# A change to a kernel

A Trainium2 kernel in raw Bass. Each change is traced through the code before it is run; then its result is given, and at the end why.

## The inputs

From the reference program:

~~~python
kernel_name = 'mk_early_fusion_d1_tok_img1024_r4_a8685e'
~~~

The reference program's inputs, by name, type and shape:

~~~text
x: float32 [8, 256, 64, 2]
txt: float32 [8, 512, 256]
L0_tok_log_dt: float32 [256]
L0_tok_inv_A_real: float32 [256, 64]
L0_tok_A_imag: float32 [256, 64]
L0_tok_B_ri: float32 [256, 64, 2]
L0_attn_Wq: float32 [256, 1024]
L0_attn_Wk: float32 [256, 256]
L0_attn_Wv: float32 [256, 256]
L0_attn_Wo: float32 [1024, 256]
L0_ffn_Wr: float32 [256, 8]
L0_ffn_br: float32 [8]
L0_ffn_W1: float32 [8, 256, 512]
L0_ffn_b1: float32 [8, 512]
L0_ffn_W2: float32 [8, 512, 256]
L0_ffn_b2: float32 [8, 256]
~~~

## The kernel

This version passes the check below. Parts that the changes do not touch are left out, as marked.

~~~python
import math
from contextlib import ExitStack
import numpy as np
import concourse.bass as bass
from concourse import mybir
P = 128
NB, SEQ, D = 8, 768, 256
IMG, TXT = 256, 512
NS = 64
HEADS, KV, DH = 16, 4, 64
GH = HEADS // KV
TT = SEQ // P
IT = IMG // P
KC = D // P
TOK = NB * SEQ
NE, FF, TOPK = 8, 512, 2
FC = FF // P
EPS = 1e-5
LOADED = (5 * KC + 2) * 16
NIT = NB * KV
# ... lines 21 to 27 stand in the diff
U32 = mybir.dt.uint32
ALU = mybir.AluOpType
ACT = mybir.ActivationFunctionType
AX = mybir.AxisListType
def hold(eng, sem, value):
    eng.wait_ge(sem, value)
    eng.nop(nofuse=True)
class Tally:
    def __init__(self, eng, sem, base=0):
        self.eng, self.sem, self.base, self.n = eng, sem, base, 0
# ... lines 38 to 41 left out
    def link(self, ins):
        self.eng.wait_ge(self.sem, self.base + self.mark(ins))
def vandermonde(nc, sem, io, ident, img_d, acc2_d, wq, wk, wv, wr, br, loaded):
    AN, BN = 4, 64
    GM = NB * AN
    HH = IMG // P
# ... lines 48 to 51 left out
    with ExitStack() as ctx:
        def sb(name, shape, dt=F32):
            return ctx.enter_context(nc.sbuf_tensor(name, shape, dt))
# ... lines 55 to 58 left out
        ex = [sb(f"ex{n}", [P, HH]) for n in range(6)]
        exi = sb("exi", [P, HH], I32)
# ... lines 61 to 74 left out
        ps = ctx.enter_context(nc.psum_tensor("ps_v", [P, 8, 512], F32))
# ... lines 76 to 80 left out
        zero = sb("v_zero", [P, SEQ // P * D])
        zero_ready, zeroed = sem("v_zero_ready"), sem("v_zeroed")
        id_ready, known, sq_ready = sem("v_id_ready"), sem("v_known"), sem("v_sq_ready")
        with nc.Block() as block:
            @block.sync
            def _(sp):
                sp.dma_start(logdt[:], io["log_dt"].rearrange("(a p) -> p a", p=P), allow_slow_non_contiguous=True).then_inc(loaded_a, 16)
                sp.dma_start(inva[:], io["inv_A_real"].rearrange("(a p) n -> p a n", p=P)).then_inc(loaded_a, 16)
                sp.dma_start(aim[:], io["A_imag"].rearrange("(a p) n -> p a n", p=P)).then_inc(loaded_a, 16)
                sp.dma_start(bri[:], io["B_ri"].rearrange("(a p) n r -> p a n r", p=P)).then_inc(loaded_a, 16)
                for c in range(NB):
                    sp.dma_start(cnat[:, c], io["x"][c].rearrange("(a p) n r -> p a n r", p=P)).then_inc(loaded_c, 16)
                for c in range(KC):
                    rows = slice(P * c, P * c + P)
                    sp.dma_start(wv[:, c], io["Wv"][rows]).then_inc(loaded, 16)
                    for h in range(2):
                        half = slice(DH // 2 * h, DH // 2 * (h + 1))
                        for w, name in ((wk, "Wk"), (wq, "Wq")):
                            sp.dma_start(w[:, c, h].rearrange("p (x d) -> p x d", d=DH // 2),
                                         io[name][rows].rearrange("p (x d) -> p x d", d=DH)[:, :, half]).then_inc(loaded, 16)
                sp.dma_start(wr[:], io["Wr"].rearrange("(k p) n -> p k n", p=P)).then_inc(loaded, 16)
                sp.dma_start(br[:], io["br"].unsqueeze(0).to_broadcast([P, NE])).then_inc(loaded, 16)
                out = img_d.rearrange("c (q j) (a b) -> j a c q b", j=4, a=AN)
                for hh in range(HH):
                    sp.wait_ge(bank_out, 4 * (hh + 1))
                    for j in range(4):
                        for a in range(AN):
                            row = AN * NB * j + NB * a
                            sp.dma_start(out[j, a][:, hh * 32:hh * 32 + 32, :], kt[row:row + NB, hh * 32:hh * 32 + 32, :]).then_inc(stored, 16)
# ... lines 110 to 112 left out
            def _(pool):
                pool.memset(ident[:], 0.0).then_inc(id_ready, 1)
                pool.wait_ge(id_ready, 1)
                pool.affine_select(out=ident[:], in_=ident[:], compare_op=ALU.not_equal, fill=1.0, base=0,
                                   pattern=[[-1, P]], channel_multiplier=1).then_inc(id_ready, 1)
# ... lines 118 to 120 left out
                for b in range(NB):
                    pool.dma_start(acc2_d[SEQ * b:SEQ * b + SEQ, :].rearrange("(p t) d -> p (t d)", p=P), zero[:]).then_inc(zeroed, 16)
                pool.wait_ge(zeroed, 16 * NB)
# ... lines 124 to 140 left out
            def _(pe):
                pe.wait_ge(id_ready, 2)
                pe.wait_ge(loaded_c, 16 * NB)
                for q in range(4):
                    for k in range(4):
                        c, r = (4 * q + k) // 2, k % 2
                        last = pe.transpose(ps[:, 1 + q, P * k:P * k + P], cnat[:, c].rearrange("p a n r -> p (a n) r")[:, :, r], ident[:])
                    last.then_inc(tr_c, 1)
                pe.wait_ge(nat_ready, 1)
                b2v = b2[:].rearrange("p a n r -> p (a n) r")
                for k, src in enumerate((zre[:], zim[:], b2v[:, :, 0], b2v[:, :, 1])):
                    last = pe.transpose(ps[:, 0, P * k:P * k + P], src, ident[:])
                last.then_inc(tr_z, 1)
                for q in range(8):
# ... lines 155 to 159 left out
                    for k in range(8):
                        for j in range(4):
                            h = 4 * (8 * (q % 4) + k) + j
                            for n, (g, w) in enumerate(((gre, wre), (gim, wim))):
                                last = pe.matmul(ps[GM * j:GM * j + GM, q, BN * k:BN * k + BN],
                                                 g[lo:lo + NS, h].rearrange("p a c -> p (a c)"),
                                                 w[lo:lo + NS, h, 0:BN], start=(n == 0), stop=(n == 1))
                    last.then_inc(bank_full, 1)
            @block.vector
            def _(v):
# ... lines 170 to 172 left out
                x, tk, kf, r, p, s = (e[:] for e in ex)
# ... lines 174 to 209 left out
                def cmul(ore, oim, ar, ai, br, bi):
                    n = ore.shape[2]
                    t1, t2, t3, t4 = (tm[k][:, 0:P * n].rearrange("p (h n) -> p h n", n=n) for k in range(4))
                    mark(v.tensor_tensor(t1, ar, br, ALU.mult))
# ... lines 214 to 224 left out
                for stage, k in enumerate(SQUARE):
                    v.nop().then_inc(known, 1)
# ... lines 227 to 239 left out
                for q in range(4):
# ... lines 241 to 244 left out
                    br, bi = (b[:, heads].unsqueeze(3).to_broadcast(shape) for b in (bare, baim))
# ... lines 246 to 252 left out
def attention(nc, sem, io, ident, img_d, oT_d, wq, wk, wv, loaded):
    STEPS = GH * TT
    HALF = SEQ // 2
    QD = 32
    NQ, NJ = P // QD, SEQ // QD
    HALFSTEPS = STEPS // 2
    RING = 4
    HH = DH // 2
# ... lines 261 to 278 left out
    LINKS = 6
    NORMS = 2 * TT + 15
    Q_MOVES, K_MOVES, V_MOVES = 4 * GH, 4, NQ * NQ
    with ExitStack() as ctx:
        def sb(name, shape, dt=F32):
            return ctx.enter_context(nc.sbuf_tensor(name, shape, dt))
# ... lines 285 to 287 left out
        xT = sb("a_xT", [P, KC, SEQ])
# ... lines 289 to 301 left out
        S = ctx.enter_context(nc.psum_tensor("ps_s", [P, 2, 2, 512], F32))
        O = ctx.enter_context(nc.psum_tensor("ps_o", [P, NQ, 512], F32))
        table_in, x_in, norm_dve, norm_ready = sem("a_table_in"), sem("a_x_in"), sem("a_norm_dve"), sem("a_norm_ready")
        x_done, x_out, v_in, set_ready = (sem(f"a_{n}") for n in ("x_done", "x_out", "v_in", "set_ready"))
        part = {"q": sem("a_q_part"), "k": sem("a_k_part")}
        q_in, k_in = ([sem(f"a_{n}_in{q}") for q in range(2)] for n in "qk")
# ... lines 308 to 310 left out
        def wait(eng, s, value):
            if not isinstance(value, int) or value > 0:
                eng.wait_ge(s, value)
# ... lines 314 to 316 left out
        def loop(eng, iteration, drain):
            for b in range(NB):
                for g in range(KV):
                    iteration(b, g)
            if drain:
                drain()
# ... lines 323 to 350 left out
        def rotate(eng, job, c, number, scratch, made, free):
            done, base = part[job], number * LINKS
# ... lines 353 to 356 left out
            eng.wait_ge(x_out, made)
            for n, (a, f) in enumerate(((lower, cos), (upper, sin), (upper, cos), (lower, sin))):
                eng.tensor_tensor(scratch[n], a, f, ALU.mult).then_inc(done, 1)
            eng.wait_ge(done, base + 4)
            if free:
                eng.wait_ge(*free)
            eng.tensor_tensor(out[:, 0, tok], scratch[0], scratch[1], ALU.subtract).then_inc(done, 1)
            eng.tensor_tensor(out[:, 1, tok], scratch[2], scratch[3], ALU.add).then_inc(done, 1)
            eng.wait_ge(done, base + LINKS)
        with nc.Block() as block:
            @block.sync
            def _(sp):
                def load(b):
                    sp.dma_start(x[:, 0:IT, :], img_d[b].rearrange("(t p) d -> p t d", p=P)).then_inc(x_in, 16)
                    sp.dma_start(x[:, IT:TT, :], io["txt"][b].rearrange("(t p) d -> p t d", p=P)).then_inc(x_in, 16)
# ... lines 372 to 389 left out
                def move_inv(i):
# ... lines 391 to 395 left out
                    for c in range(2):
                        sp.dma_start(invrow[DH * c:DH * c + DH].rearrange("p h t q s -> p (h t q s)"),
                                     inv_d[HALFSTEPS * c:HALFSTEPS * c + HALFSTEPS].rearrange("n q s -> (n q s)").unsqueeze(0).to_broadcast([DH, HALFSTEPS * P])).then_inc(inv_in, 16)
                def store(i):
                    hold(sp, o_done, i + 1)
                    sp.dma_start(oT_d[i], o[:].rearrange("p h t q s -> p h (t q s)")).then_inc(o_stored, 16)
# ... lines 402 to 427 left out
                sp.dma_start(table[:], io["rotary"]).then_inc(table_in, 16)
# ... lines 429 to 431 left out
                loop(sp, iteration, drain)
            @block.tensor
            def _(pe):
                def project(X, job, c, h, xn, g):
                    if job == "n":
                        for m in range(4):
                            k, t = (4 * c + m) // TT, (4 * c + m) % TT
                            last = pe.transpose(X[:, P * m:P * m + P], x[:, t, P * k:P * k + P], ident[:])
                    elif job == "v":
                        for t in range(2):
                            tok = slice(P * (2 * c + t), P * (2 * c + t) + P)
                            for k in range(KC):
                                last = pe.matmul(X[:, KV * DH * t:KV * DH * (t + 1)], xn[:, k, tok], wv[:, k, :], start=(k == 0), stop=(k == KC - 1))
                    else:
                        for k in range(KC):
                            w = wq[:, k, h, P * g:P * g + P] if job == "q" else wk[:, k, h, :]
                            last = pe.matmul(X[:, 0:HALF], w, xn[:, k, HALF * c:HALF * c + HALF], start=(k == 0), stop=(k == KC - 1))
                    last.then_inc(x_done, 1)
                def scores(b, g, s):
# ... lines 451 to 456 left out
                    for r in range(2):
                        rows = slice(DH * r, DH * r + DH)
                        last = pe.matmul(S[:, s % 2, r, 0:HALF], qT[rows, par, 2 * hp + c, P * t:P * t + P], kT[rows, par, :], start=True, stop=True)
                    last.then_inc(scores_ready, 1)
                def values(par, j):
                    for c in range(2):
                        for q in range(NQ):
                            rows = slice(QD * q, QD * q + QD)
                            last = pe.matmul(O[DH * c:DH * c + DH, q, 0:HALF], vrep[rows, j % NQ, j // NQ, :], keys(par, c, j, rows),
                                             start=(j == 0), stop=(j == NJ - 1))
                    last.then_inc(pv_done, 1)
# ... lines 468 to 475 left out
                def iteration(b, g):
                    i = b * KV + g
                    for s in range(STEPS):
# ... lines 479 to 481 left out
                        for n, (job, c, h) in jobs_at(b, g, s):
# ... lines 483 to 487 left out
                            project(O[:, n % NQ], job, c, h, xT, (g + 2) % KV)
# ... lines 489 to 493 left out
                for n, (job, c, h) in enumerate(FIRST):
                    wait(pe, x_out, len(N_JOBS) if n == len(N_JOBS) else n - NQ + 1)
                    project(O[:, n % NQ], job, c, h, xT, 0 if n < FIRST_AT["q1"] else 1)
                pe.wait_ge(x_out, FIRST_AT["q1"])
                loop(pe, iteration, drain)
            @block.scalar
            def _(act):
                def evacuate(X, n, job, c, h, free):
# ... lines 502 to 504 left out
                    if job == "n":
                        out = act.activation(xT[:].rearrange("p c s -> p (c s)")[:, 4 * P * c:4 * P * (c + 1)], X, ACT.Copy)
# ... lines 507 to 513 left out
                def exps(i, par, s):
                    act.wait_ge(max_ready, i * STEPS + s + 1)
                    wait(act, t_ready, i * STEPS + s - RING + 1)
                    act.activation(prob[:, s % RING, :].rearrange("p (r k) -> p r k", r=2), S[:, s % 2, :, 0:HALF], ACT.Exp,
                                   bias=nmax[:, s % RING:s % RING + 1], scale=1.0,
# ... lines 519 to 556 left out
                loop(act, iteration, drain)
            @block.gpsimd
            def _(pool):
                scratch = [prod[:, n, :] for n in range(4)]
                def normalise(n):
                    hold(pool, norm_dve, n * NORMS + NORMS)
                    for t in range(TT):
                        last = pool.tensor_scalar(x[:, t, :], x[:, t, :], mv[:, t, 0:1], y[:, t:t + 1], ALU.subtract, ALU.mult)
                    last.then_inc(norm_ready, 1)
# ... lines 566 to 586 left out
                loop(pool, iteration, lambda: scale_o(NIT - 1))
            @block.vector
            def _(v):
                def stats(n, at):
# ... lines 591 to 598 left out
                    if at == 0:
                        v.wait_ge(x_in, n * 32 + 32)
# ... lines 601 to 605 left out
                    elif at == 2:
                        v.wait_ge(norm_dve, k.base + k.n)
                        for t in range(TT):
                            k.mark(v.bn_aggr(mv[:, t, :], st[:, t, :]))
                        v.wait_ge(norm_dve, k.base + k.n)
                        link(v.tensor_scalar(ve[:], mv[:, :, 1], EPS, None, ALU.add))
                    elif at == 3:
                        link(v.tensor_scalar(y[:].bitcast(I32), ve[:].bitcast(I32), 1, None, ALU.arith_shift_right))
                        link(v.tensor_scalar(y[:].bitcast(I32), y[:].bitcast(I32), -1.0, float(0x5f3759df), ALU.mult, ALU.add))
# ... lines 615 to 617 left out
                def maxima(i, s):
                    v.wait_ge(scores_ready, i * STEPS + s + 1)
                    v.tensor_reduce(nmax[:, s % RING:s % RING + 1], S[:, s % 2, :, 0:HALF], AX.XY, ALU.max, negate=True).then_inc(max_ready, 1)
                def turn(i, par, s):
# ... lines 622 to 624 left out
                    v.transpose(turned(par, s), prob[:, s % RING, :]).then_inc(t_ready, 1)
# ... lines 626 to 644 left out
                v.memset(inv[:], 1.0).then_inc(set_ready, 1)
                v.wait_ge(set_ready, 1)
                v.wait_ge(table_in, 16)
                flat = probT[:].rearrange("p a b q -> p (a b q)")
# ... lines 649 to 655 stand in the diff
            return ctx.enter_context(nc.sbuf_tensor(name, shape, dt))
        below, ones = sb("r_below", [P, P]), sb("r_ones", [P, P])
        eight = sb("r_eight", [P, NE])
# ... lines 659 to 665 stand in the diff
        hot = sb("r_hot", [P, TOPK, TT, NE])
        mask, off, slot = sb("r_mask", [P, TT, NE]), sb("r_off", [P, TT, NE]), sb("r_slot", [P, TT, NE])
        pick = sb("r_pick", [P, TOPK, TT, NE])
# ... lines 669 to 676 stand in the diff
        L = ctx.enter_context(nc.psum_tensor("ps_rl", [P, 512], F32))
        C = ctx.enter_context(nc.psum_tensor("ps_rc", [P, 2, TT, NE], F32))
        const, wo_in = sem("r_const"), sem("r_wo_in")
# ... lines 680 to 692 stand in the diff
            iteration(0, 0)
            with eng.Fori(0, (NB - 2) // 2) as k:
                iteration(k * 2 + 1, 1)
                iteration(k * 2 + 2, 0)
            iteration(NB - 1, 1)
            drain()
        first = lambda b: isinstance(b, int) and b == 0
        with nc.Block() as block:
            @block.sync
            def _(sp):
# ... lines 703 to 708 stand in the diff
                        for g in range(KV):
                            sp.dma_start(oT[:, q, g, :, tok], oT_b[b][:, g, :, tok]).then_inc(oT_in[2 * q + half], 16)
                assert NE == NB
                load(0, 0)
                for b in range(NB):
                    if b + 1 < NB:
                        sp.wait_ge(oT_free, b * TT + 3)
                        load(b + 1, (b + 1) % 2)
                    sp.dma_start(b1[:, b], io["b1"][b].rearrange("(c p) -> p c", p=P), allow_slow_non_contiguous=True).then_inc(weights_in, 16)
                    sp.dma_start(w2[:, b], io["W2"][b].rearrange("(c p) f -> p c f", p=P)).then_inc(weights_in, 16)
                    sp.dma_start(b2[:, b], io["b2"][b].unsqueeze(0).to_broadcast([P, D])).then_inc(weights_in, 16)
                sp.wait_ge(weights_in, 3 * NE * 16)
# ... lines 721 to 729 stand in the diff
            def _(pool):
                pool.memset(ones[:], 1.0).then_inc(const, 1)
                pool.wait_ge(const, 1)
                pool.affine_select(out=below[:], in_=ones[:], compare_op=ALU.is_gt, fill=0.0, base=0,
                                   pattern=[[1, P]], channel_multiplier=-1).then_inc(const, 1)
                pool.iota(eight[:], [[1, NE]], base=0, channel_multiplier=0, allow_small_or_imprecise_dtypes=True).then_inc(const, 1)
# ... lines 736 to 756 stand in the diff
                    pe.wait_ge(oT_in[2 * q + t // 3], (b >> 1) * (KV * 16) + KV * 16)
                    pe.wait_ge(h1_ready, b * TT + t + 1)
                    for c in range(KV * 2):
                        last = pe.matmul(A[:, t % 3, 0:D], oT[:, q, c // 2, c % 2, P * t:P * t + P], wo[:, c, :], start=(c == 0), stop=(c == KV * 2 - 1))
                    last.then_inc(oT_free, 1)
                def turn(b, q):
                    pe.wait_ge(xn_ready, b + 1)
                    for n in range(3):
                        for m in range(4):
                            c, t = (4 * n + m) // TT, (4 * n + m) % TT
                            last = pe.transpose(XT[:, n, P * m:P * m + P], xn[:, q, t, P * c:P * c + P], ident[:])
                        last.then_inc(tr_done, 1)
                def logits(b):
                    pe.wait_ge(xT_ready, b * 3 + 3)
                    pe.wait_ge(mask_ready, b + 1)
                    for t in range(TT):
                        for c in range(KC):
                            last = pe.matmul(L[:, NE * t:NE * t + NE], xT[:, c, P * t:P * t + P], wr[:, c, :], start=(c == 0), stop=(c == KC - 1))
                    last.then_inc(lg_done, 1)
# ... lines 776 to 794 left out
                pe.wait_ge(const, 4)
                pe.wait_ge(wo_in, 16)
                loop(iteration, drain, pe)
            @block.scalar
            def _(act):
                def root(b):
                    act.wait_ge(var_ready, b + 1)
                    act.activation(sd[:], ve[:], ACT.Sqrt).then_inc(sd_ready, 1)
                def turned(b):
# ... lines 804 to 812 stand in the diff
                def load(b, q):
                    act.dma_start(h1[:, b, 0:IT, :], img_d[b].rearrange("(t p) d -> p t d", p=P)).then_inc(h_in[q], 16)
# ... lines 815 to 831 stand in the diff
                def add(b, q, t):
                    if t == 0:
                        v.wait_ge(h_in[q], (b >> 1) * 32 + 32)
                    if t < TT:
                        v.wait_ge(oT_free, b * TT + t + 4)
                        v.tensor_tensor(h1[:, b, t, :], A[:, t % 3, 0:D], h1[:, b, t, :], ALU.add).then_inc(h1_ready, 1)
                    if t > 0:
                        hold(v, h1_ready, b * TT + t + 3)
                        v.bn_stats(st[:, t - 1, :], h1[:, b, t - 1, :]).then_inc(norm_dve, 1)
                def norm(b, q):
                    k = Tally(v, norm_dve, b * NORM)
                    k.n = TT
                    hold(v, norm_dve, k.base + k.n)
                    for t in range(TT):
                        k.mark(v.bn_aggr(mv[:, t, :], st[:, t, :]))
                    v.wait_ge(norm_dve, k.base + k.n)
# ... lines 848 to 854 left out
                    v.tensor_tensor(rstd[:], y[:], y2[:], ALU.mult).then_inc(rstd_ready, 1)
                    v.wait_ge(rstd_ready, b + 1)
                    v.wait_ge(xn_free, b + 1)
                    for t in range(TT):
                        last = v.tensor_scalar(xn[:, q, t, 0:D], h1[:, b, t, :], mv[:, t, 0:1], rstd[:, t:t + 1], ALU.subtract, ALU.mult)
                    last.then_inc(xn_ready, 1)
                def choose(b):
                    k = Tally(v, pick_dve, b * PICK)
                    v.wait_ge(lg_done, b + 1)
                    k.mark(v.tensor_tensor(lg[:], L[:, 0:TT * NE].rearrange("p (t e) -> p t e", e=NE), br[:].unsqueeze(1).to_broadcast([P, TT, NE]), ALU.add))
                    hold(v, pick_dve, k.base + k.n)
                    for t in range(TT):
                        k.mark(v.max(m8[:, t, :], lg[:, t, :]))
                    hold(v, pick_dve, k.base + k.n)
                    for t in range(TT):
                        k.mark(v.max_index(i8[:, t, :], m8[:, t, :], lg[:, t, :]))
                    v.wait_ge(pick_dve, k.base + k.n)
                    k.link(v.tensor_copy(top[:], i8[:, :, 0:TOPK]))
                    for e in range(TOPK):
                        k.mark(v.tensor_tensor(hot[:, e], eight[:].unsqueeze(1).to_broadcast([P, TT, NE]),
                                               top[:, :, e:e + 1].to_broadcast([P, TT, NE]), ALU.is_equal))
                    v.wait_ge(pick_dve, k.base + k.n)
                    assert k.n == PICK
                    v.tensor_tensor(mask[:], hot[:, 0], hot[:, 1], ALU.add).then_inc(mask_ready, 1)
                    v.tensor_tensor(dl[:], m8[:, :, 1], m8[:, :, 0], ALU.subtract).then_inc(gap_ready, 1)
                def place(b, q):
                    k = Tally(v, place_dve, b * PLACE)
# ... lines 882 to 891 stand in the diff
                        out = off[:, t + 1, :] if t < TT - 1 else run[:]
                        k.link(v.tensor_tensor(out, off[:, t, :], C[:, 1, t, :], ALU.add))
                    k.link(v.tensor_tensor(slot[:], off[:], C[:, 0], ALU.add))
                    for e in range(TOPK):
                        k.mark(v.tensor_tensor(pick[:, e], hot[:, e], slot[:], ALU.mult))
                    v.wait_ge(place_dve, k.base + k.n)
                    k.mark(v.tensor_reduce(posf[:], pick[:], AX.X, ALU.add))
                    v.wait_ge(place_dve, k.base + k.n)
                    assert k.n == PLACE, k.n
                    v.tensor_copy(idx[:, q], posf[:]).then_inc(idx_ready, 1)
# ... lines 902 to 909 left out
                def drain():
                    choose(NB - 1)
                    place(NB - 1, 1)
                    tile_table(v, sb, table_dve, run, base, tile_no, exp_i, src_i, tail_i, held_by).then_inc(table_ready, 1)
# ... lines 914 to 920 stand in the diff
def tile_table(v, sb, dve, run, base, j, exp_i, src_i, tail_i, held_by):
    n, cnt, end = sb("t_n", [P, NE]), sb("t_cnt", [P, NE]), sb("t_end", [P, NE])
    ni = sb("t_ni", [P, NE], I32)
    last = sb("t_last", [P, 1])
    jr, e, start, ind = (sb(f"t_{x}", [P, NT]) for x in ("jr", "e", "start", "ind"))
    k = Tally(v, dve)
    link, mark = k.link, k.mark
    mark(v.tensor_copy(tail_i[:], run[:]))
    mark(v.memset(e[:], 0.0))
    mark(v.memset(start[:], 0.0))
    link(v.tensor_tensor(n[:], run[:], base[:], ALU.subtract))
# ... lines 932 to 937 left out
    link(v.tensor_scalar(last[:], end[:, NE - 1:NE], -1.0, None, ALU.add))
    link(v.tensor_scalar(jr[:], j[:], last[:], None, ALU.min))
# ... lines 940 to 943 left out
    link(v.tensor_tensor(start[:], jr[:], start[:], ALU.subtract))
    link(v.tensor_scalar(start[:], start[:], float(P), None, ALU.mult))
    mark(v.tensor_copy(exp_i[:], e[:]))
# ... lines 947 to 959 stand in the diff
        hT, y = sb("e_hT", [P, 2, FF]), sb("e_y", [P, RING, D])
# ... lines 961 to 967 stand in the diff
        gate_dve, gate_ready, bias_ready = sem("e_gate_dve"), sem("e_gate_ready"), sem("e_bias_ready")
# ... lines 969 to 982 stand in the diff
            return table[0:1, bass.ds(j, 1)]
        with nc.Block() as block:
            @block.sync
# ... lines 986 to 1006 stand in the diff
                    q = n % 2
                    pe.wait_ge(x_in[n], (j >> 2) * 16 + 16)
                    wait(pe, xT_ready, j - 1)
                    for c in range(KC):
                        last = pe.transpose(X[:, q, P * c:P * c + P], x[:, n, P * c:P * c + P], ident[:])
                    last.then_inc(xt_done, 1)
                def up(j, n):
                    q = n % 2
                    pe.wait_ge(w1_in[n], (j >> 2) * 16 + 16)
                    pe.wait_ge(xT_ready, j + 1)
                    wait(pe, hT_ready, j - 1)
                    for f in range(FC):
                        for c in range(KC):
                            last = pe.matmul(H[:, q, P * f:P * f + P], w1[:, n, c, P * f:P * f + P], xT[:, q, P * c:P * c + P], start=(c == 0), stop=(c == KC - 1))
                    last.then_inc(h_done, 1)
                def down(j, q, ex):
                    pe.wait_ge(hT_ready, j + 1)
                    wait(pe, y_ready, j - 1)
                    for c in range(FC):
                        last = pe.matmul(Y[:, q, 0:D], hT[:, q, P * c:P * c + P], w2[:, bass.ds(ex, 1), c, :], start=(c == 0), stop=(c == FC - 1))
                    last.then_inc(y_done, 1)
                def expert(j):
                    return pe.value_load(at(exp_i, j), min_val=0, max_val=NE - 1)
                def tile(j, n):
                    q = n % 2
                    if more(j, 1):
                        turn_x(j + 1, (n + 1) % RING)
                    up(j, n)
                    if not (isinstance(j, int) and j == 0):
                        down(j - 1, 1 - q, expert(j - 1))
                turn_x(0, 0)
                loop(pe, tile)
                down(NT - 1, 1, expert(NT - 1))
            @block.scalar
            def _(act):
                def copy_x(j, q):
                    act.wait_ge(xt_done, j + 1)
                    wait(act, h_done, j - 1)
                    act.activation(xT[:, q, :], X[:, q, 0:D], ACT.Copy).then_inc(xT_ready, 1)
                def relu_h(j, n):
# ... lines 1047 to 1050 left out
                    for f in range(FC):
                        last = act.activation(hT[:, q, P * f:P * f + P], H[:, q, P * f:P * f + P], ACT.Relu, bias=b1_now[:, n, f:f + 1], scale=1.0)
                    last.then_inc(hT_ready, 1)
                def tile(j, n):
                    q = n % 2
                    if more(j, 1):
                        copy_x(j + 1, 1 - q)
                    relu_h(j, n)
                copy_x(0, 0)
# ... lines 1060 to 1072 stand in the diff
            @block.vector
            def _(v):
                def bias_h(j, n):
                    ex = v.value_load(at(exp_i, j), min_val=0, max_val=NE - 1)
                    wait(v, hT_ready, j - RING + 1)
                    v.tensor_copy(b1_now[:, n, :], b1[:, bass.ds(ex, 1), :].rearrange("p o f -> p (o f)")).then_inc(b1_ready, 1)
                def bias_y(j, n):
                    q = n % 2
                    ex = v.value_load(at(exp_i, j), min_val=0, max_val=NE - 1)
                    v.wait_ge(y_done, j + 1)
# ... lines 1083 to 1103 stand in the diff
    io = dict(x=x, txt=txt, log_dt=log_dt, inv_A_real=inv_A_real, A_imag=A_imag, B_ri=B_ri, Wo=Wo, Wr=Wr, br=br,
              W1=W1, b1=b1, W2=W2, b2=b2, rotary=rotary, Wq=Wq, Wk=Wk, Wv=Wv)
    img_d = nc.dram_tensor("img_d", (NB, IMG, D), F32, kind="Internal").ap()
# ... lines 1107 to 1113 stand in the diff
        def sem(name):
            return ctx.enter_context(nc.semaphore(name))
        ident = sb("ident", [P, P])
        wr, br = sb("wr", [P, KC, NE]), sb("br", [P, NE])
        with ExitStack() as held:
# ... lines 1119 to 1122 left out
            vandermonde(nc, sem, io, ident, img_d, acc2_d, wq, wk, wv, wr, br, loaded)
            attention(nc, sem, io, ident, img_d, oT_d, wq, wk, wv, loaded)
        wo = sb("wo", [P, KV * 2, D])
        h1 = sb("h1", [P, NB, TT, D])
        run, base = sb("run", [P, NE]), sb("base", [P, NE])
        exp_i, src_i = sb("exp_i", [P, NT], I32), sb("src_i", [P, NT], I32)
        tail_i, held_by = sb("tail_i", [P, NE], I32), sb("held_by", [P, NT])
        with ExitStack() as held:
# ... lines 1131 to 1138 stand in the diff
            def rows(d, b):
                return d[SEQ * b:SEQ * b + SEQ, :].rearrange("(p t) d -> p (t d)", p=P)
            def place(b):
                return out[b].rearrange("(p t) d -> p (t d)", p=P)
            @block.sync
            def _(sp):
                for b in range(NB):
                    sp.dma_start(place(b), rows(acc_d, b)).then_inc(copied[b], 16)
            @block.gpsimd
            def _(pool):
                for b in range(NB):
                    pool.wait_ge(copied[b], 16)
                    pool.dma_start(place(b), rows(acc2_d, b), accum_op=ALU.add, max_dma_last_dim=6144).then_inc(summed, 16)
                pool.wait_ge(summed, 16 * NB)
def rotary_tables():
    f = np.float32
    inv_freq = (f(1.0) / f(10000.0) ** (np.arange(0, DH, 2, dtype=f) / f(DH))).astype(f)
    angle = inv_freq[:, None] * np.arange(SEQ, dtype=f)[None, :]
# ... lines 1157 to 1160 left out
def kernel(**inputs):
# ... lines 1162 to 1167 left out
    for name, a in [(n, inputs[n]) for n in _INS] + [("rotary", rotary_tables())]:
        a = _np.ascontiguousarray(a)
        arrays[f"in_{name}_dram"] = a
        args.append(nc.dram_tensor(f"in_{name}_dram", a.shape, _mybir.dt.from_np(a.dtype), kind="ExternalInput").ap())
    args.append(nc.dram_tensor("out_0_dram", (NB, SEQ, D), F32, kind="ExternalOutput").ap())
# ... lines 1173 to 1175 left out
~~~

## The check

Each version is built for the chip and then run in the instruction-level simulator with its race detector on. The run must end, and the outputs must be finite and agree with the reference within bounds. A version can fail by a data race, a semaphore race, a deadlock, NaN or inf, wrong values, a read of memory that it has not written, or a refusal by the build. The simulator fills memory that was never written with NaN and refuses most reads of bytes that still belong to an earlier tile. The race detector takes semaphore waits and drains, with what follows from them, as order. Queue order serves between TensorE's matmuls and transposes, except in the row-tile case below; on another engine it does not order a compute instruction's write after an earlier compute instruction's read, whatever the distance. It also counts as data races, when nothing orders them, two engines on one PSUM bank and 32-partition quadrant, reads included; two matmuls from different row tiles of one tiling mode into one bank and quadrant; and two Pool instructions in which different Q7 cores both read or both write the same 16 partitions, the cores being counted from each operand's start partition. A wait on an engine's compute instruction covers its earlier compute instructions. Most reads of SBUF or PSUM bytes last written under another tensor's name are refused, padding included.

## Change 1, to the kernel above

~~~diff
--- before.py
+++ after.py
@@ -21,7 +21,7 @@
 STRIDE = TOK + P
 SLOTS = NE * STRIDE
 NT = TOK * TOPK // P + NE
-DX = D + 8
+MX = 8
 F32 = mybir.dt.float32
 F32R = mybir.dt.float32r
 I32 = mybir.dt.int32
@@ -649,7 +649,7 @@
                 for c in range(2):
                     rotate(v, "k", c, c, [flat[:, HALF * n:HALF * n + HALF] for n in range(4)], FIRST_AT["k"] + 2 * c + 2, None)
                 loop(v, iteration, drain)
-def route(nc, sem, io, ident, img_d, oT_d, xs_d, acc_d, h1, run, base, exp_i, src_i, tail_i, held_by, wo, wr, br, weights, weights_in):
+def route(nc, sem, io, ident, img_d, oT_d, xn_d, meta_d, acc_d, h1, run, base, exp_i, src_i, tail_i, held_by, wo, wr, br, weights, weights_in):
     w2, b1, b2 = weights
     with ExitStack() as ctx:
         def sb(name, shape, dt=F32):
@@ -659,7 +659,7 @@
         oT = sb("r_oT", [P, 2, KV, 2, SEQ])
         st, mv = sb("r_st", [P, TT, 6]), sb("r_mv", [P, TT, 2])
         ve, sd, y, y2, rstd = (sb(f"r_s{n}", [P, TT]) for n in range(5))
-        xn = sb("r_xn", [P, 2, TT, DX])
+        xn, meta = sb("r_xn", [P, 2, TT, D]), sb("r_meta", [P, 2, TT, MX])
         xT = sb("r_xT", [P, KC, SEQ])
         lg, m8, i8 = sb("r_lg", [P, TT, NE]), sb("r_m8", [P, TT, 8]), sb("r_i8", [P, TT, 8], U32)
         top = sb("r_top", [P, TT, TOPK])
@@ -669,8 +669,8 @@
         posf = sb("r_posf", [P, TOPK, TT])
         idx = sb("r_idx", [P, 2, TOPK, TT], U32)
         gr = sb("r_gr", [P, TT])
-        tile_no, pads = sb("r_tile_no", [P, NT]), sb("r_pads", [P, DX])
-        tok_i = sb("r_tok_i", [P, NB, TT], I32)
+        tile_no, pads = sb("r_tile_no", [P, NT]), sb("r_pads", [P, MX])
+        tok_i, blank = sb("r_tok_i", [P, NB, TT], I32), sb("r_blank", [P, D])
         dl, ex, den = (sb(f"r_g{n}", [P, TT]) for n in range(3))
         A = ctx.enter_context(nc.psum_tensor("ps_ra", [P, 3, 512], F32))
         XT = ctx.enter_context(nc.psum_tensor("ps_rx", [P, 3, 512], F32))
@@ -680,13 +680,14 @@
         h_in = [sem(f"r_h_in{q}") for q in range(2)]
         oT_in = [sem(f"r_oT_in{q}") for q in range(4)]
         oT_free, h1_ready, var_ready, sd_ready, xn_ready = (sem(f"r_{n}") for n in ("oT_free", "h1_ready", "var_ready", "sd_ready", "xn_ready"))
-        rstd_ready, run_ready, xn_free = sem("r_rstd_ready"), sem("r_run_ready"), sem("r_xn_free")
+        rstd_ready, run_ready, xn_free, meta_free = sem("r_rstd_ready"), sem("r_run_ready"), sem("r_xn_free"), sem("r_meta_free")
         tr_done, xT_ready, lg_done = sem("r_tr_done"), sem("r_xT_ready"), sem("r_lg_done")
         mask_ready, count_done, gap_ready, ex_ready, idx_ready = (sem(f"r_{n}") for n in ("mask_ready", "count_done", "gap_ready", "ex_ready", "idx_ready"))
         table_dve, table_ready, zeroed = (sem(f"r_{n}") for n in ("table_dve", "table_ready", "zeroed"))
         h_stored = sem("r_h_stored")
         norm_dve, pick_dve, place_dve = sem("r_norm_dve"), sem("r_pick_dve"), sem("r_place_dve")
         scattered = [sem(f"r_scattered{q}") for q in range(2)]
+        xn_stored, pads_stored = [sem(f"r_xn_stored{q}") for q in range(2)], sem("r_pads_stored")
         TURN_AT, LOGITS_AT = 2, 3
         NORM, PICK, PLACE = 2 * TT + 4, 2 * TT + 4, TT + 7
         def loop(iteration, drain, eng):
@@ -703,6 +704,8 @@
                 oT_b = oT_d.rearrange("(b g) p h s -> b p g h s", g=KV)
                 sp.dma_start(wo[:], io["Wo"].rearrange("(k p) n -> p k n", p=P)).then_inc(wo_in, 16)
                 sp.nop().then_inc(oT_free, 3)
+                sp.wait_ge(const, 9)
+                sp.dma_start(xn_d[TOK:TOK + P, :], blank[:]).then_inc(pads_stored, 16)
                 def load(b, q):
                     for half in range(2):
                         tok = slice(SEQ // 2 * half, SEQ // 2 * (half + 1))
@@ -721,9 +724,12 @@
                 sp.wait_ge(table_ready, 1)
                 for x in range(NE):
                     row = sp.value_load(tail_i[0:1, x:x + 1], min_val=x * STRIDE, max_val=x * STRIDE + TOK)
-                    sp.dma_start(xs_d[bass.ds(row, P), :], pads[:]).then_inc(zeroed, 16)
+                    sp.dma_start(meta_d[bass.ds(row, P), :], pads[:]).then_inc(zeroed, 16)
                 sp.wait_ge(zeroed, 16 * NE)
                 sp.wait_ge(h_stored, 16 * NB)
+                sp.wait_ge(pads_stored, 16)
+                for q in range(2):
+                    sp.wait_ge(xn_stored[q], 16 * (NB // 2))
                 for q in range(2):
                     sp.wait_ge(scattered[q], NB // 2 * TT * TOPK * 16)
             @block.gpsimd
@@ -736,21 +742,23 @@
                 pool.iota(base[:], [[STRIDE, NE]], base=0, channel_multiplier=0, allow_small_or_imprecise_dtypes=True).then_inc(const, 1)
                 pool.iota(tile_no[:], [[1, NT]], base=0, channel_multiplier=0, allow_small_or_imprecise_dtypes=True).then_inc(const, 1)
                 pool.memset(pads[:], 0.0).then_inc(const, 1)
-                pool.memset(xn[:, :, :, D + 5:DX], 0.0).then_inc(const, 1)
+                pool.memset(meta[:, :, :, 5:MX], 0.0).then_inc(const, 1)
                 pool.iota(tok_i[:], [[SEQ, NB], [P, TT]], base=0, channel_multiplier=1).then_inc(const, 1)
+                pool.memset(blank[:], 0.0).then_inc(const, 1)
                 pool.wait_ge(const, 6)
-                pool.memset(pads[:, D + 1:D + 1 + TOPK], -2.0).then_inc(const, 1)
-                pool.iota(pads[:, D:D + 1].bitcast(I32), [[0, 1]], base=TOK, channel_multiplier=1).then_inc(const, 1)
+                pool.memset(pads[:, 1:1 + TOPK], -2.0).then_inc(const, 1)
+                pool.iota(pads[:, 0:1].bitcast(I32), [[0, 1]], base=TOK, channel_multiplier=1).then_inc(const, 1)
                 pool.nop().then_inc(xn_free, 2)
+                pool.nop().then_inc(meta_free, 2)
                 with pool.Fori(0, NB // 2) as k:
                     for q in range(2):
                         hold(pool, idx_ready, k * 2 + q + 2)
                         for t in range(TT):
                             for e in range(TOPK):
-                                pool.indirect_dma_start(out=xs_d, out_offset=bass.IndirectOffsetOnAxis(ap=idx[:, q, e, t:t + 1], axis=0),
-                                                        in_=xn[:, q, t, :], in_offset=None).then_inc(scattered[q], 16)
+                                pool.indirect_dma_start(out=meta_d, out_offset=bass.IndirectOffsetOnAxis(ap=idx[:, q, e, t:t + 1], axis=0),
+                                                        in_=meta[:, q, t, :], in_offset=None).then_inc(scattered[q], 16)
                         pool.wait_ge(scattered[q], k * (TT * TOPK * 16) + TT * TOPK * 16)
-                        pool.nop().then_inc(xn_free, 1)
+                        pool.nop().then_inc(meta_free, 1)
             @block.tensor
             def _(pe):
                 def project(b, q, t):
@@ -804,9 +812,14 @@
                     for n in range(3):
                         act.wait_ge(tr_done, b * 3 + n + 1)
                         act.activation(xT[:].rearrange("p c s -> p (c s)")[:, 512 * n:512 * n + 512], XT[:, n], ACT.Copy).then_inc(xT_ready, 1)
-                def exp_gap(b):
+                def store_xn(b, q):
+                    hold(act, xn_ready, b + 1)
+                    act.dma_start(xn_d[bass.ds(b * SEQ, SEQ), :].rearrange("(t p) d -> p t d", p=P), xn[:, q]).then_inc(xn_stored[q], 16)
+                def exp_gap(b, q):
                     act.wait_ge(gap_ready, b + 1)
                     act.activation(ex[:], dl[:], ACT.Exp).then_inc(ex_ready, 1)
+                    act.wait_ge(xn_stored[q], (b >> 1) * 16 + 16)
+                    act.nop().then_inc(xn_free, 1)
                 def store(b):
                     act.wait_ge(h1_ready, b * TT + (TT + 3))
                     act.dma_start(acc_d[bass.ds(b * SEQ, SEQ), :].rearrange("(t p) d -> p t d", p=P), h1[:, b]).then_inc(h_stored, 16)
@@ -815,17 +828,19 @@
                     act.dma_start(h1[:, b, IT:TT, :], io["txt"][b].rearrange("(t p) d -> p t d", p=P)).then_inc(h_in[q], 16)
                 def iteration(b, q):
                     if not first(b):
+                        store_xn(b - 1, 1 - q)
                         turned(b - 1)
                         if not isinstance(b, int):
                             load(b + 1, 1 - q)
-                        exp_gap(b - 1)
+                        exp_gap(b - 1, 1 - q)
                     root(b)
                     store(b)
                 load(0, 0)
                 load(1, 1)
                 def drain():
+                    store_xn(NB - 1, 1)
                     turned(NB - 1)
-                    exp_gap(NB - 1)
+                    exp_gap(NB - 1, 1)
                 loop(iteration, drain, act)
             @block.vector
             def _(v):
@@ -882,10 +897,11 @@
                     v.wait_ge(ex_ready, b + 1)
                     k.link(v.tensor_scalar(den[:], ex[:], 1.0, None, ALU.add))
                     k.link(v.reciprocal(gr[:], den[:]))
-                    v.tensor_copy(xn[:, q, :, D].bitcast(I32), tok_i[:, b, :])
-                    v.tensor_copy(xn[:, q, :, D + 1:D + 1 + TOPK], top[:])
-                    v.tensor_copy(xn[:, q, :, D + 3], gr[:])
-                    v.tensor_tensor(xn[:, q, :, D + 4], ex[:], gr[:], ALU.mult)
+                    v.wait_ge(meta_free, b + 1)
+                    v.tensor_copy(meta[:, q, :, 0].bitcast(I32), tok_i[:, b, :])
+                    v.tensor_copy(meta[:, q, :, 1:1 + TOPK], top[:])
+                    v.tensor_copy(meta[:, q, :, 3], gr[:])
+                    v.tensor_tensor(meta[:, q, :, 4], ex[:], gr[:], ALU.mult)
                     v.wait_ge(count_done, b + 1)
                     k.link(v.tensor_copy(off[:, 0, :], run[:]))
                     for t in range(TT):
@@ -914,7 +930,7 @@
                 v.nop().then_inc(h1_ready, 3)
                 v.nop().then_inc(mask_ready, 1)
                 v.nop().then_inc(idx_ready, 1)
-                v.wait_ge(const, 10)
+                v.wait_ge(const, 11)
                 v.tensor_copy(run[:], base[:]).then_inc(run_ready, 1)
                 v.wait_ge(run_ready, 1)
                 loop(iteration, drain, v)
@@ -947,13 +963,14 @@
     link(v.tensor_scalar(ind[:], j[:], last[:], None, ALU.is_gt))
     mark(v.scalar_tensor_tensor(out=held_by[:], in0=ind[:], scalar=-2.0 * NE, in1=e[:], op0=ALU.mult, op1=ALU.add))
     return v.scalar_tensor_tensor(out=src_i[:], in0=e[:], scalar=float(STRIDE), in1=start[:], op0=ALU.mult, op1=ALU.add)
-def experts(nc, sem, io, ident, xs_d, acc_d, acc2_d, exp_i, src_i, held_by, weights):
+def experts(nc, sem, io, ident, xn_d, meta_d, acc_d, acc2_d, exp_i, src_i, held_by, weights):
     RING = 4
     w2, b1, b2 = weights
     with ExitStack() as ctx:
         def sb(name, shape, dt=F32):
             return ctx.enter_context(nc.sbuf_tensor(name, shape, dt))
-        x, xT = sb("e_x", [P, RING, DX]), sb("e_xT", [P, 2, D])
+        x, xT = sb("e_x", [P, RING, D]), sb("e_xT", [P, 2, D])
+        meta, from_i = sb("e_meta", [P, NT, MX]), sb("e_from_i", [P, RING], U32)
         is_it, share = sb("e_is_it", [P, RING, TOPK]), sb("e_share", [P, RING, TOPK])
         gate, row_i = sb("e_gate", [P, RING]), sb("e_row_i", [P, RING], U32)
         w1, b1_now = sb("e_w1", [P, RING, KC, FF]), sb("e_b1_now", [P, RING, FC])
@@ -961,7 +978,8 @@
         X = ctx.enter_context(nc.psum_tensor("ps_ex", [P, 2, 512], F32))
         H = ctx.enter_context(nc.psum_tensor("ps_eh", [P, 2, 512], F32))
         Y = ctx.enter_context(nc.psum_tensor("ps_ey", [P, 2, 512], F32))
-        x_in, w1_in = ([sem(f"e_{n}_in{q}") for q in range(RING)] for n in ("x", "w1"))
+        x_in, w1_in, meta_in = ([sem(f"e_{n}_in{q}") for q in range(RING)] for n in ("x", "w1", "meta"))
+        from_ready = sem("e_from_ready")
         xt_done, xT_ready, h_done, b1_ready, hT_ready, y_done, y_ready = (
             sem(f"e_{n}") for n in ("xt_done", "xT_ready", "h_done", "b1_ready", "hT_ready", "y_done", "y_ready"))
         added = [sem(f"e_added{q}") for q in range(2)]
@@ -969,14 +987,14 @@
         def wait(eng, s, value):
             if not isinstance(value, int) or value > 0:
                 eng.wait_ge(s, value)
-        def loop(eng, tile):
+        def loop(eng, tile, last=1):
             for n in range(RING):
                 tile(n, n)
-            with eng.Fori(1, NT // RING - 1) as k:
+            with eng.Fori(1, NT // RING - last) as k:
                 for n in range(RING):
                     tile(k * RING + n, n)
-            for n in range(RING):
-                tile(NT - RING + n, n)
+            for j in range(NT - last * RING, NT):
+                tile(j, j % RING)
         def more(j, ahead):
             return not (isinstance(j, int) and j + ahead >= NT)
         def at(table, j):
@@ -986,21 +1004,24 @@
             def _(sp):
                 def load(j, n):
                     row = sp.value_load(at(src_i, j), min_val=0, max_val=SLOTS - P)
-                    sp.dma_start(x[:, n, :], xs_d[bass.ds(row, P), :]).then_inc(x_in[n], 16)
+                    sp.dma_start(meta[:, bass.ds(j, 1), :].rearrange("p o m -> p (o m)"), meta_d[bass.ds(row, P), :]).then_inc(meta_in[n], 16)
                 def load_w1(j, n):
                     ex = sp.value_load(at(exp_i, j), min_val=0, max_val=NE - 1)
                     sp.dma_start(w1[:, n], io["W1"][bass.ds(ex, 1)].rearrange("o (c p) f -> p (o c) f", p=P)).then_inc(w1_in[n], 16)
                 for n in range(RING):
                     load(n, n)
+                for n in range(RING):
                     load_w1(n, n)
+                    hold(sp, meta_in[n], 16)
+                    load(RING + n, n)
                 def tile(j, n):
+                    if more(j, 2 * RING):
+                        hold(sp, meta_in[n], (j >> 2) * 16 + 32)
+                        load(j + 2 * RING, n)
                     if more(j, RING):
-                        hold(sp, xt_done, j + 1)
-                        hold(sp, gate_ready, j + 1)
-                        load(j + RING, n)
                         hold(sp, h_done, j + 1)
                         load_w1(j + RING, n)
-                loop(sp, tile)
+                loop(sp, tile, 2)
             @block.tensor
             def _(pe):
                 def turn_x(j, n):
@@ -1060,13 +1081,22 @@
                 loop(act, tile)
             @block.gpsimd
             def _(pool):
+                def fetch(j, n):
+                    hold(pool, from_ready, j + 1)
+                    pool.indirect_dma_start(out=x[:, n, :], out_offset=None, in_=xn_d,
+                                            in_offset=bass.IndirectOffsetOnAxis(ap=from_i[:, n:n + 1], axis=0)).then_inc(x_in[n], 16)
                 def tile(j, n):
+                    if more(j, RING):
+                        hold(pool, xt_done, j + 1)
+                        fetch(j + RING, n)
                     hold(pool, y_ready, j + 1)
                     q = n % 2
                     if not (isinstance(j, int) and j < 2):
                         hold(pool, added[q], (j >> 1) * 16)
                     pool.indirect_dma_start(out=(acc_d, acc2_d)[q], out_offset=bass.IndirectOffsetOnAxis(ap=row_i[:, n:n + 1], axis=0),
                                             in_=y[:, n, :], in_offset=None, compute_op=ALU.add).then_inc(added[q], 16)
+                for n in range(RING):
+                    fetch(n, n)
                 loop(pool, tile)
                 for q in range(2):
                     pool.wait_ge(added[q], NT // 2 * 16)
@@ -1083,21 +1113,29 @@
                     v.tensor_tensor(y[:, n, :], Y[:, q, 0:D], b2[:, bass.ds(ex, 1), :].rearrange("p o f -> p (o f)"), ALU.add).then_inc(bias_ready, 1)
                     hold(v, bias_ready, j + 1)
                     v.tensor_scalar(y[:, n, :], y[:, n, :], gate[:, n:n + 1], None, ALU.mult).then_inc(y_ready, 1)
+                def source(j, n):
+                    hold(v, meta_in[n], (j >> 2) * 16 + 16)
+                    if not (isinstance(j, int) and j < RING):
+                        hold(v, x_in[n], ((j - RING) >> 2) * 16 + 16)
+                    v.tensor_copy(from_i[:, n:n + 1], meta[:, bass.ds(j, 1), 0:1].rearrange("p o m -> p (o m)").bitcast(U32)).then_inc(from_ready, 1)
                 def gates(j, n):
-                    hold(v, x_in[n], (j >> 2) * 16 + 16)
                     if not (isinstance(j, int) and j < RING):
                         hold(v, added[n % 2], ((j - RING) >> 1) * 16 + 16)
-                    v.tensor_copy(row_i[:, n:n + 1], x[:, n, D:D + 1].bitcast(U32))
-                    v.tensor_tensor(is_it[:, n, :], x[:, n, D + 1:D + 1 + TOPK], held_by[:, bass.ds(j, 1)].to_broadcast([P, TOPK]), ALU.is_equal).then_inc(gate_dve, 1)
+                    v.tensor_copy(row_i[:, n:n + 1], meta[:, bass.ds(j, 1), 0:1].rearrange("p o m -> p (o m)").bitcast(U32))
+                    v.tensor_tensor(is_it[:, n, :], meta[:, bass.ds(j, 1), 1:1 + TOPK].rearrange("p o m -> p (o m)"), held_by[:, bass.ds(j, 1)].to_broadcast([P, TOPK]), ALU.is_equal).then_inc(gate_dve, 1)
                     hold(v, gate_dve, j * 2 + 1)
-                    v.tensor_tensor(share[:, n, :], is_it[:, n, :], x[:, n, D + 3:D + 3 + TOPK], ALU.mult).then_inc(gate_dve, 1)
+                    v.tensor_tensor(share[:, n, :], is_it[:, n, :], meta[:, bass.ds(j, 1), 3:3 + TOPK].rearrange("p o m -> p (o m)"), ALU.mult).then_inc(gate_dve, 1)
                     hold(v, gate_dve, j * 2 + 2)
                     v.tensor_tensor(gate[:, n:n + 1], share[:, n, 0:1], share[:, n, 1:2], ALU.add).then_inc(gate_ready, 1)
                 def tile(j, n):
                     bias_h(j, n)
                     gates(j, n)
+                    if more(j, RING):
+                        source(j + RING, n)
                     if not (isinstance(j, int) and j == 0):
                         bias_y(j - 1, (n - 1) % RING)
+                for n in range(RING):
+                    source(n, n)
                 loop(v, tile)
                 bias_y(NT - 1, RING - 1)
 def program(nc, x, txt, log_dt, inv_A_real, A_imag, B_ri, Wq, Wk, Wv, Wo, Wr, br, W1, b1, W2, b2, rotary, out):
@@ -1107,7 +1145,8 @@
     oT_d = nc.dram_tensor("oT_d", (NIT, P, 2, SEQ), F32, kind="Internal").ap()
     acc_d = nc.dram_tensor("acc_d", (TOK + P, D), F32, kind="Internal").ap()
     acc2_d = nc.dram_tensor("acc2_d", (TOK + P, D), F32, kind="Internal").ap()
-    xs_d = nc.dram_tensor("xs_d", (SLOTS, DX), F32, kind="Internal").ap()
+    xn_d = nc.dram_tensor("xn_d", (TOK + P, D), F32, kind="Internal").ap()
+    meta_d = nc.dram_tensor("meta_d", (SLOTS, MX), F32, kind="Internal").ap()
     with ExitStack() as ctx:
         def sb(name, shape, dt=F32):
             return ctx.enter_context(nc.sbuf_tensor(name, shape, dt))
@@ -1131,8 +1170,8 @@
             def weight(name, shape):
                 return held.enter_context(nc.sbuf_tensor(name, shape, F32))
             weights = (weight("ew2", [P, NE, FC, D]), weight("eb1", [P, NE, FC]), weight("eb2", [P, NE, D]))
-            route(nc, sem, io, ident, img_d, oT_d, xs_d, acc_d, h1, run, base, exp_i, src_i, tail_i, held_by, wo, wr, br, weights, sem("weights_in"))
-            experts(nc, sem, io, ident, xs_d, acc_d, acc2_d, exp_i, src_i, held_by, weights)
+            route(nc, sem, io, ident, img_d, oT_d, xn_d, meta_d, acc_d, h1, run, base, exp_i, src_i, tail_i, held_by, wo, wr, br, weights, sem("weights_in"))
+            experts(nc, sem, io, ident, xn_d, meta_d, acc_d, acc2_d, exp_i, src_i, held_by, weights)
         with nc.Block() as block:
             copied = [sem(f"copied{b}") for b in range(NB)]
             summed = sem("summed")
~~~

### Trace

1. The hunks in order.
   - Constants: `DX` (264) goes and `MX = 8` comes.
   - `route` buffers: `xn` is cut to D columns; `meta` [P,2,TT,8], `pads` [P,8] and `blank` [P,256] are new or resized.
   - `route` semaphores: `meta_free`, `xn_stored[2]`, `pads_stored`.
   - `route` SP: stores `blank` to `xn_d[TOK:TOK+P]`, sends pads to `meta_d`, adds final waits.
   - `route` Pool: 11 `const` increments; scatters `meta` instead of `xn`; releases `meta_free`.
   - `route` ACT: `store_xn`, and `exp_gap` now releases `xn_free`.
   - `route` DVE: `place` writes `meta`; the start waits for `const` 11.
   - `experts` buffers: `x` of D columns, `meta` [P,104,8], `from_i` [P,4]; `meta_in[4]`, `from_ready`; `loop` takes `last`.
   - `experts` SP loads meta; Pool `fetch` gathers x; DVE `source` fills `from_i`; `gates` reads `meta`.
   - DRAM: `xn_d`, `meta_d` replace `xs_d`.

2. `const`. Pool's order is ones 1, below 2, eight 3, base 4, tile_no 5, pads 6, meta tail 7, tok_i 8, blank 9, pads[1:3] 10, pads[0] 11. `pool.wait_ge(const, 6)` still covers the full memset of `pads`. SP's `wait_ge(const, 9)` covers `blank`, all increments coming from one engine. DVE's 11 is the total. The two later pads writes touch different columns and each core keeps its own partitions. SP waits on nothing that Pool needs SP for, so no cycle arises here.

3. `xn_free` now has two incrementing engines: Pool +2 once, ACT +1 per image. Can ACT's increment meet a wait meant for Pool's? `norm(0)` waits 1. ACT's first increment follows `gap_ready` 1, which DVE raises in `choose(0)`, after `norm(0)`. So the first wait is met by Pool alone, and Pool's 2 already satisfies `norm(1)`. `norm(2)` waits 3 = 2 + `exp_gap(0)`, and `norm(7)` waits 8 = 2 + six. No ambiguity.

4. Reuse of `xn[:, q]`. Image b+2 overwrites what the store DMA and the PE transposes of b read. The store is covered by `act.wait_ge(xn_stored[q], (b >> 1) * 16 + 16)` ahead of the nop: b=0 gives 16 on q 0, b=2 gives 32, b=7 gives 64 on q 1. Each store on a q is waited for before the next on that q, so full counts do not mix. The transposes are covered because DVE's `choose(b)` waits `lg_done`, which PE raises after `turn(b)`. `store_xn` itself holds `xn_ready` b+1, raised by the last of six DVE writes.

5. ACT stalls? In iteration b, `store_xn(b-1)` needs `xn_ready` b, which `turned(b-1)` already needed through `tr_done`. `exp_gap(b-1)` adds only a wait on a DMA already issued. `norm(b)` needs the release from `exp_gap(b-2)`, earlier in ACT's queue than `root(b)`. No cycle.

6. `meta` in `route`. Columns 0, 1:3, 3 and 4 are written in `place`, 5:8 by Pool's memset, so all eight are written before a scatter. `v.wait_ge(meta_free, b + 1)`: b=0,1 pass on 2; b=2 needs 3, Pool's release after the scatters of image 0. The old `xn_free` wait also guarded `idx[:, q]`; is that lost? `idx` is written at the end of `place`, after the `meta_free` wait on the same queue, and that wait means the scatters have finished. `idx_ready` on the later copy covers the meta writes.

7. Row numbers. `tok_i` is 768b + 128t + p, and `store_xn` writes `xn_d` as "(t p) d -> p t d" from row 768b, so row 768b+128t+p holds token p of t. Pad rows carry TOK+p, and those rows are the zeros from `blank`. Thus every gathered row is written and below TOK+128. SP waits for `xn_stored` 64 on both q, `pads_stored`, `zeroed` and `scattered` before that block ends. `meta_d` slots follow the old slots and tail scheme, with only the row width changed.

8. Experts' SP loop. NT = 12288/128 + 8 = 104. With `last=2`: j = 0..3, then k = 1..23 giving 4..95, then 96..103. The symbolic trips load at most 95+8 = 103; for j ≥ 96 `more(j, 8)` is false, and `more(j, 4)` is true to 99. The other engines' `last=1` gives 4..99, then 100..103, and their symbolic j+4 reaches 103.

9. `meta_in[n]`: `load(n)` brings 16, then `hold(sp, meta_in[n], 16)` precedes `load(4+n)` bringing 32. Tile 0 holds 32 before `load(8)`; tile 4 holds 48; tile 95 holds 23·16+32 = 400 before `load(103)`, the 26th. One DMA at a time per semaphore, so DVE's `(j >> 2) * 16 + 16` is exact. Each tile has its own meta column block, so nothing is overwritten.

10. `from_i` and `x` rings. `source(j+4)` holds `x_in[n]` for fetch j before overwriting `from_i[:, n]`: j+4=4 waits 16, j+4=103 waits 400. `fetch(j+4)` holds `xt_done` j+1, so PE has finished reading x slot n and has itself waited for fetch j. It then holds `from_ready` j+5: four initial sources, then one per DVE tile, so tile j raises exactly j+5. No later fetch can touch `x_in[n]` while DVE waits, as it needs that source first.

11. Experts' cycles. Pool tile j waits for `source(j+4)` in DVE tile j, placed before `bias_y(j-1)`. DVE tile j needs scatter j-4 from Pool tile j-4, which needs `y_ready` j-3 from DVE tile j-3; that is earlier. `source(j+4)` needs fetch j, issued ahead of scatter j-4. Its meta load is in SP tile j-4, behind `h_done` j-4 only, i.e. PE's `up(j-5)`. PE's `turn_x(j)` needs fetch j from Pool tile j-4. Every edge points backwards; at the start, sources 0..3 need only the four initial meta loads.

12. `gates` lost its `x_in` hold. It reads `meta[:, j]`, for which DVE held `meta_in` in `source(j)` four tiles earlier or in the preamble. `row_i` is still protected by the `added` hold. The `gate_ready` hold vanished from SP together with the x slot reads that it protected. `gate` is read in `bias_y` behind `bias_ready`, whose instruction comes after `gates(j)`.

13. Operands. The scatter and gather are issued from GpSimd, where the Trainium skill puts indirect DMAs. Register offsets on both sides of a DMA already occur in `acc_d[bass.ds(b * SEQ, SEQ), :]` with `h1[:, b]`. The `rearrange("p o m -> p (o m)")` of `1:1 + TOPK` merges a unit dim of step 8 with two elements; the result is two adjacent words, expressible as one step-1 run. How strictly the builder checks that merge is not printed. Partitions come from dim 0 everywhere.

14. Space. `route` is net 0 (`blank` +1024, `pads` −1024, `xn` −384, `meta` +384). `experts` grows by 3328 + 16 − 128 = 3216 bytes, beside residents of roughly 130 KiB, far from the Trainium skill's 208 KiB usable. Nine more semaphores are added; the total is partly in left-out lines.

15. Weighing. No race, cycle or unwritten read was found. The riskiest new access is the gather into `x[:, n]` through the recycled `from_i[:, n]`; `hold(v, x_in[n], ((j - RING) >> 2) * 16 + 16)` and `hold(pool, xt_done, j + 1)` close it. What remains is the unit-dim merge in step 13 at build time. The forecast is a pass.

Verdict before the run: it passes the check (chance of passing: 83 in 100).

### Result

The version passed the check. It also gave the right result on a Trainium2 chip.

## Why change 1 passed

A near version failed with a data race:

~~~text
RaceCondition: Single-core race (core 0)
READ(e_from_i) without proper synchronization with prior op WRITE(e_from_i) which is DVE instruction #2527, but this READ is only synchronized with DVE instructions through #2526.
Prior Instruction I-24017 : DVE TensorCopy out=[dt.uint32@e_from_i_set:[[4, 128], [1, 1]]] in=[dt.uint32@e_meta_set:[[832, 128], [1, 1]]]  update:S[e_from_ready]++1
Current Instruction I-24043 : DVE TensorCopy out=[dt.uint32@e_row_i_set:[[4, 128], [1, 1]]] in=[dt.uint32@e_from_i_set:[[4, 128], [1, 1]]] 
~~~

From that version to this one:

~~~diff
--- before.py
+++ after.py
@@ -1122,5 +1122,5 @@
                     if not (isinstance(j, int) and j < RING):
                         hold(v, added[n % 2], ((j - RING) >> 1) * 16 + 16)
-                    v.tensor_copy(row_i[:, n:n + 1], from_i[:, n:n + 1])
+                    v.tensor_copy(row_i[:, n:n + 1], meta[:, bass.ds(j, 1), 0:1].rearrange("p o m -> p (o m)").bitcast(U32))
                     v.tensor_tensor(is_it[:, n, :], meta[:, bass.ds(j, 1), 1:1 + TOPK].rearrange("p o m -> p (o m)"), held_by[:, bass.ds(j, 1)].to_broadcast([P, TOPK]), ALU.is_equal).then_inc(gate_dve, 1)
                     hold(v, gate_dve, j * 2 + 1)
~~~

The easiest place to break was the VectorE copy that fills `row_i` in `gates`. Rule (check statement and message): VectorE queue order does not order a read after an earlier VectorE write; a semaphore wait or a drain must. The Trainium skill agrees, having measured stale same-engine reads.

The passing version reads `meta[:, bass.ds(j, 1), 0:1]`. A DMA wrote those bytes, and `hold(v, meta_in[n], (j >> 2) * 16 + 16)` in `source(j)` waited for it earlier on the same queue.

The near version read `from_i[:, n:n + 1]` instead, which VectorE's own `tensor_copy` in `source` writes. That copy raises `from_ready`, and only Pool waits on it. The message pairs I-24017, writing `e_from_i` and raising `from_ready`, with I-24043, copying `e_from_i` to `e_row_i`.

The columns are not printed. The pair is likely `source(0)` and `gates(0)`: `bias_h(0)` has no wait, and no wait between covers the copy. Before `gates(1)`, `hold(v, gate_dve, 1)` covers all four opening sources. From j=2 on, `bias_y(j-2)` waits for `y_done` j-1, which follows `turn_x(j)`, hence `fetch(j)`, hence `source(j)`.

The passing version ran right on a chip; no chip run of the near version is shown.

The trace in hindsight. The forecast was right. Step 12 decided it: `gates` reads `meta[:, j]` behind `meta_in`, waited for in `source(j)`; step 10 closes the `from_i` ring. Step 11 is false in "behind `h_done` j-4 only": SP tile j-4 also holds `hold(sp, meta_in[n], (j >> 2) * 16 + 32)` before that load. That hold waits for the load of meta tile j, issued in SP tile j-8 or, for j below 8, the preamble, so no cycle follows. Step 13's doubt about the unit-dim merge was a guess about the builder, and the build settles it. Step 14's semaphore total rested partly on left-out lines; the build settles that too.

To carry over. When a change lets a VectorE instruction read a small buffer that VectorE itself writes, check the first trip for a wait that covers the write; waits for other purposes may cover only later trips. Reading the DMA-written original behind its completion wait needs none.
